# Attention projections of batches 1–7 computed as accumulated PSUM rows, with f2 turned back into columns through DRAM

A Trainium2 kernel in raw Bass, reviewed for correctness before it was run.

## The reference

~~~python
import numpy as np
import jax
import jax.numpy as jnp
def _softmax(x, axis=-1):
    return jax.nn.softmax(x, axis=axis)
def _gelu(x):
    return jax.nn.gelu(x, approximate=True)
def _silu(x):
    return jax.nn.silu(x)
def _sigmoid(x):
    return jax.nn.sigmoid(x)
def _layernorm(x, axis=-1, eps=1e-05):
    m = jnp.mean(x, axis=axis, keepdims=True)
    v = jnp.var(x, axis=axis, keepdims=True)
    return (x - m) / jnp.sqrt(v + eps)
def _scatter_add(tgt, idx, src, axis=0):
    return tgt.at[idx].add(src)
def _segment_sum(src, seg, n):
    return jax.ops.segment_sum(src, seg, n)
kernel_name = 'mk_adj_seq_d2_adj_r2_4c0839'
def setup_inputs(seed: int=0):
    np.random.seed(seed)
    _w = jnp.asarray
    def _rec_inputs():
        import jax
        import jax.numpy as jnp
        _gk = jax.random.key(seed)
        x = -0.0005207 + 1.001 * jax.random.normal(jax.random.fold_in(_gk, 1), (8, 2048, 128), jnp.float32)
        _a = jax.random.bernoulli(jax.random.fold_in(_gk, 2), 0.000976562, (8, 2048, 2048))
        _a = jnp.logical_or(_a, jnp.swapaxes(_a, -1, -2))
        _a = jnp.logical_or(_a, jnp.eye(2048, dtype=bool))
        _af = _a.astype(jnp.float32)
        _af = _af * jax.random.uniform(jax.random.fold_in(_gk, 3), (8, 2048, 2048), jnp.float32, 0.05, 1)
        adj = _af
        return (x, adj)
    x, adj = _rec_inputs()
    def _L0_gnn_setup():
        import jax, jax.numpy as jnp
        import numpy as np
        ALPHA = 0.2
        key = jax.random.key(seed)
        ks = jax.random.split(key, 6)
        B, N, F_IN, F_OUT = (4, 2048, 128, 128)
        return {'input': jax.random.normal(ks[0], (B, N, F_IN), dtype=jnp.float32), 'adj': jax.random.uniform(ks[1], (B, N, N), dtype=jnp.float32), 'W': jax.random.normal(ks[2], (F_IN, F_OUT), dtype=jnp.float32) * (np.sqrt(2.0) / np.sqrt(F_IN)), 'a1': jax.random.normal(ks[3], (F_OUT, 1), dtype=jnp.float32) * 0.1, 'a2': jax.random.normal(ks[4], (F_OUT, 1), dtype=jnp.float32) * 0.1, 'bias': jax.random.normal(ks[5], (N, F_OUT), dtype=jnp.float32) * 0.02}
    _L0_gnn_all = _L0_gnn_setup()
    _L0_gnn_in = {k: v for k, v in _L0_gnn_all.items() if k in ('W', 'a1', 'a2', 'bias')}
    del _L0_gnn_all
    def _L1_gnn_setup():
        import jax, jax.numpy as jnp
        import numpy as np
        BN_EPS = 1e-05
        key = jax.random.key(seed)
        k1, k2, k3, k4 = jax.random.split(key, 4)
        B, N, F = (4, 2048, 128)
        x = jax.random.normal(k1, (B, N, F), dtype=jnp.float32)
        adj = jax.random.uniform(k2, (B, N, N), dtype=jnp.float32)
        W = jax.random.normal(k3, (F, F), dtype=jnp.float32) * (1.0 / np.sqrt(F))
        b = jax.random.normal(k4, (F,), dtype=jnp.float32) * 0.01
        gamma = jnp.ones((F,), dtype=jnp.float32)
        beta = jnp.zeros((F,), dtype=jnp.float32)
        return {'x': x, 'adj': adj, 'W': W, 'b': b, 'gamma': gamma, 'beta': beta}
    _L1_gnn_all = _L1_gnn_setup()
    _L1_gnn_in = {k: v for k, v in _L1_gnn_all.items() if k in ('W', 'b', 'gamma', 'beta')}
    del _L1_gnn_all
    return {'x': x, 'adj': adj, 'L0_gnn_W': _L0_gnn_in['W'], 'L0_gnn_a1': _L0_gnn_in['a1'], 'L0_gnn_a2': _L0_gnn_in['a2'], 'L0_gnn_bias': _L0_gnn_in['bias'], 'L1_gnn_W': _L1_gnn_in['W'], 'L1_gnn_b': _L1_gnn_in['b'], 'L1_gnn_gamma': _L1_gnn_in['gamma'], 'L1_gnn_beta': _L1_gnn_in['beta']}
def reference(x, adj, L0_gnn_W, L0_gnn_a1, L0_gnn_a2, L0_gnn_bias, L1_gnn_W, L1_gnn_b, L1_gnn_gamma, L1_gnn_beta):
    import jax
    import jax.numpy as jnp
    def _L0_gnn_ref(input, adj, W, a1, a2, bias):
        import jax, jax.numpy as jnp
        import numpy as np
        ALPHA = 0.2
        h = jnp.einsum('bnf,fo->bno', input, W)
        f1 = h @ a1
        f2 = h @ a2
        e = f1 + jnp.swapaxes(f2, 1, 2)
        e = jnp.where(e >= 0, e, ALPHA * e)
        attention = jax.nn.softmax(adj * e, axis=1)
        h_prime = jnp.einsum('bij,bjo->bio', attention, h) + bias[None, :, :]
        return h_prime + input
    def _L1_gnn_ref(x, adj, W, b, gamma, beta):
        import jax, jax.numpy as jnp
        import numpy as np
        BN_EPS = 1e-05
        support = jnp.einsum('bnd,df->bnf', x, W) + b
        y = jnp.einsum('bnm,bmf->bnf', adj, support)
        mean = jnp.mean(y, axis=(0, 1))
        var = jnp.mean(jnp.square(y - mean), axis=(0, 1))
        y = (y - mean) * jax.lax.rsqrt(var + BN_EPS) * gamma + beta
        y = jax.nn.relu(y)
        return y + x
    x = _L0_gnn_ref(x, adj, L0_gnn_W, L0_gnn_a1, L0_gnn_a2, L0_gnn_bias)
    x = _L1_gnn_ref(x, adj, L1_gnn_W, L1_gnn_b, L1_gnn_gamma, L1_gnn_beta)
    return x
_drawn_inputs = setup_inputs
def setup_inputs(seed=0):
    import zlib
    import numpy as np
    out = dict(_drawn_inputs(seed))
    spreads = {'L1_gnn_gamma': (1.0, 0.2), 'L1_gnn_beta': (0.0, 0.1)}
    factors = {'L0_gnn_bias': 2.853, 'L1_gnn_b': 8.0}
    for name, (base, spread) in spreads.items():
        noise = np.random.default_rng([zlib.crc32(name.encode()), seed]).standard_normal(out[name].shape)
        drawn = base * np.exp(spread * noise) if base else spread * noise
        out[name] = jnp.asarray(drawn.astype(out[name].dtype))
    for name, factor in factors.items():
        out[name] = (out[name] * factor).astype(out[name].dtype)
    return out
~~~

## The kernel before

This version passed the check below.

~~~python
from contextlib import ExitStack
import concourse.bass as bass
from concourse import mybir
F32 = mybir.dt.float32
F32R = mybir.dt.float32r
ALU = mybir.AluOpType
ACT = mybir.ActivationFunctionType
ALPHA = 0.2
BN_EPS = 1e-5
P = 128
FA1, FA2, FB2 = 2, 0, 1
SCRATCH = 1024
class Batch:
    def __init__(self, n, half, par):
        self.n, self.half, self.par = n, half, par
    def next(self):
        return Batch(self.n + 1, self.half if self.par == 0 else self.half + 1, 1 - self.par)
    def prev(self):
        return Batch(self.n - 1, self.half if self.par == 1 else self.half - 1, 1 - self.par)
def build(nc, adjT, xT, biasT, W, WT, a12, W1, b1, gamma, beta, outT):
    B, F, N = xT.shape
    NT = N // P
    CH = 512
    NC = N // CH
    TC = CH // P
    PRE = 2
    SLOTS = NT + PRE
    LEAD = 3
    ER = 4
    SPLIT = [1, 3, 5, 7, 9, 11, 13, 15]
    WHOLE = [t for t in range(NT) if t not in SPLIT]
    NS = NC * len(SPLIT)
    SIGMA = list(range(PRE, NT - 2)) + [1, NT - 2, NT - 1, 0]
    assert NT % ER == 0 and len(SPLIT) % 2 == 0 and NT - 1 in SPLIT and 0 in WHOLE
    assert F == P and B == 8 and NT == 16 and sorted(SIGMA) == list(range(NT))
    def slot_of(par, t):
        return NT + t if (par and t < PRE) else t
    X_STAGE = {0: slot_of(1, 0), 1: slot_of(1, 1), **{b: NT - B + b for b in range(2, B)}}
    STAGED = set(X_STAGE[b] for b in range(1, B))
    F_STEP = {b: (4 * b - 4) // 3 for b in range(1, B)}
    TURN_STEP = F_STEP[B - 1] + 1
    with ExitStack() as ctx:
        def sb(name, shape, dt=F32):
            return ctx.enter_context(nc.sbuf_tensor(name, shape, dt))
        def sb_two_types(name, name_r, shape):
            place = -(-nc.sbuf_base // 32) * 32
            tensor = sb(name, shape)
            return tensor, nc.alloc_sbuf_tensor_at(name_r, shape, F32R, offset=place)
        def sem(name):
            return ctx.enter_context(nc.semaphore(name))
        f1_rows = nc.dram_tensor("f1_rows", [B, N], F32, kind="Internal").ap()
        xp_dram = nc.dram_tensor("xp_dram", [B, P, N], F32, kind="Internal").ap()
        y_dram = nc.dram_tensor("y_dram", [B, P, N], F32, kind="Internal").ap()
        slots = [sb(f"adj_slot{s}", [P, N]) for s in range(SLOTS)]
        scores, exp_lo = zip(*[sb_two_types(f"scores{e}", f"exp_lo{e}", [P, N]) for e in range(ER)])
        f1_all = [sb("f1_even", [P, N]), sb("f1_odd", [P, N])]
        region = [sb("region_even", [P, N]), sb("region_odd", [P, N])]
        exp_hi = [sb(f"exp_hi{c}", [P, CH], F32R) for c in range(NC)]
        hz, hz_lo = zip(*[sb_two_types(f"hz{e}", f"hz_lo{e}", [P, P]) for e in range(ER)])
        hz_hi = [sb(f"hz_hi{e}", [P, P], F32R) for e in range(2)]
        w_sb = sb("w_sb", [P, P])
        w1_sb = sb("w1_sb", [P, P])
        b1_sb = sb("b1_sb", [P, P])
        a12_sb = sb("a12_sb", [P, 2])
        wa_sb = sb("wa_sb", [P, 3])
        f12 = sb("f12", [P, B, NT, 2])
        mx = sb("mx", [P, ER])
        neg_mx = sb("neg_mx", [P, ER])
        zsum = sb("zsum", [P, ER])
        rz = sb("rz", [P, ER])
        stats = sb("stats", [P, B, NC, 6])
        mv = sb("mv", [P, 2])
        gb = sb("gb", [P, 2])
        eps = sb("eps", [P, 1])
        bn = sb("bn", [P, 4])
        wt_sb = scores[ER - 1][:, 0:P]
        ident = region[1][:, 0:P]
        f1_row = region[1][0:(B - 1) * NT, P:2 * P]
        wa1_cols = region[1][:, 2 * P:3 * P]
        fa1 = region[1][:, 3 * P:3 * P + (B - 1) * NT]
        acc0 = [ctx.enter_context(nc.psum_tensor(f"acc0_{c}", [P, CH], F32)) for c in range(NC)]
        acc1 = [ctx.enter_context(nc.psum_tensor(f"acc1_{c}", [P, CH], F32)) for c in range(NC)]
        slot_loaded = [sem(f"slot_loaded{s}") for s in range(SLOTS)]
        wt_loaded, w_loaded, w1_loaded = sem("wt_loaded"), sem("w_loaded"), sem("w1_loaded")
        a12_loaded, b1_loaded = sem("a12_loaded"), sem("b1_loaded")
        bias_loaded = [sem(f"bias_loaded{c}") for c in range(NC)]
        gb_loaded = sem("gb_loaded")
        f1_stored, f1_loaded = sem("f1_stored"), [sem("f1_loaded_even"), sem("f1_loaded_odd")]
        x0_loaded = [sem(f"x0_loaded{c}") for c in range(NC)]
        x_loaded = [sem(f"x_loaded{c}") for c in range(NC)]
        xp_stored = [sem(f"xp_stored{c}") for c in range(NC)]
        y_stored = [sem(f"y_stored{c}") for c in range(NC)]
        out_stored = sem("out_stored")
        wa_mm, f1_mm, f_mm, f_turned = sem("wa_mm"), sem("f1_mm"), sem("f_mm"), sem("f_turned")
        h_mm, sup_mm = sem("h_mm"), sem("sup_mm")
        whole_used = sem("whole_used")
        split_used = sem("split_used")
        l1_tile, l1_chunk = sem("l1_tile"), sem("l1_chunk")
        f1_out = sem("f1_out")
        hi_done, lo_done = sem("hi_done"), sem("lo_done")
        relu_out, neg_done, exp_done = sem("relu_out"), sem("neg_done"), sem("exp_done")
        h_out, y_out, sqrt_done, relu_done = sem("h_out"), sem("y_out"), sem("sqrt_done"), sem("relu_done")
        wa_out, f_out, row_out = sem("wa_out"), sem("f_out"), sem("row_out")
        leaky_done, score_begun = sem("leaky_done"), sem("score_begun")
        max_done, rz_done = sem("max_done"), sem("rz_done")
        xp_done, sup_out, stats_done = sem("xp_done"), sem("sup_out"), sem("stats_done")
        eps_set, mv_done, bn_done, sum_done = sem("eps_set"), sem("mv_done"), sem("bn_done"), sem("sum_done")
        hz_scaled = sem("hz_scaled")
        ident_set, hz_done, xb_done = sem("ident_set"), sem("hz_done"), sem("xb_done")
        def f_bank(b):
            return acc1[3 * (b % 2)]
        def cols(c):
            return slice(c * CH, (c + 1) * CH)
        def tile_cols(t):
            return slice(t * P, (t + 1) * P)
        def adj_value(bt, t):
            if t == 0:
                return 16 * (bt.half + 1)
            if t < PRE:
                return 16 * (bt.n + 1)
            return 16 * (bt.n + 1 + (t in STAGED))
        def chunk_count(bt, t, c):
            return NS * bt.n + NC * SPLIT.index(t) + c + 1
        def wait_l0(eng, bt, t):
            if t in SPLIT:
                eng.wait_ge(split_used, chunk_count(bt, t, NC - 1))
            else:
                eng.wait_ge(whole_used, len(WHOLE) * bt.n + WHOLE.index(t) + 1)
        def wait_l1(eng, bt, k):
            if k == NT - 1:
                eng.wait_ge(l1_chunk, NC * (bt.n + 1))
            else:
                eng.wait_ge(l1_tile, (NT - 1) * bt.n + k + 1)
        def wait_ring(eng, bt, t):
            if t >= ER:
                wait_l0(eng, bt, t - ER)
            elif not is_first(bt):
                wait_l0(eng, bt.prev(), t - ER + NT)
        def is_first(bt):
            return isinstance(bt.n, int) and bt.n == 0
        def is_last(bt):
            return isinstance(bt.n, int) and bt.n == B - 1
        def steps(eng, step):
            step(Batch(0, 0, 0))
            with eng.Fori(0, (B - 2) // 2) as i:
                step(Batch(2 * i + 1, i, 1))
                step(Batch(2 * i + 2, i + 1, 0))
            step(Batch(B - 1, (B - 1) // 2, 1))
        loads = [(y_dram, b, "y") for b in range(B - 1)]
        order = [x for b in range(B - 1) for x in (("y", b), ("xp", b))] + [("xp", B - 1)]
        places = list(range(PRE)) + [slot_of(1, t) for t in SIGMA]
        home = dict(zip(order, places))
        earlier = {s: 0 for s in range(SLOTS)}
        for b in range(B):
            for t in range(NT):
                earlier[slot_of(b % 2, t)] += 1
        for s in STAGED:
            earlier[s] += 1
        for b in range(2, B):
            earlier[slot_of(b % 2, 1)] += 1
        block = ctx.enter_context(nc.Block())
        @block.sync
        def _(sp):
            def load_adj(bt, t):
                s = slot_of(bt.par, t)
                sp.dma_start(slots[s][:, :], adjT[bt.n, tile_cols(t), :]).then_inc(slot_loaded[s], 16)
            def load_x(b, s):
                sp.dma_start(slots[s][:, :], xT[b]).then_inc(slot_loaded[s], 16)
            def load_residual(bt, c):
                sp.wait_ge(hz_done, NT * bt.n + TC * (c + 1))
                sp.dma_start(region[bt.par][:, cols(c)], xT[bt.n][:, cols(c)]).then_inc(x_loaded[c], 16)
            def load_f1(bt):
                if not (isinstance(bt.n, int) and bt.n < 2):
                    sp.wait_ge(xb_done, NC * (bt.n - 1))
                sp.dma_start(f1_all[bt.par][:, :], f1_rows[bt.n].partition_broadcast(P)).then_inc(f1_loaded[bt.par], 16)
            def load_bias(bt):
                sp.wait_ge(leaky_done, NT * (bt.n + 1))
                for c in range(NC):
                    sp.dma_start(f1_all[bt.par][:, cols(c)], biasT[:, cols(c)]).then_inc(bias_loaded[c], 16)
            def store_xp(bt):
                for c in range(NC):
                    sp.wait_ge(xp_done, NC * bt.n + c + 1)
                    sp.dma_start(xp_dram[bt.n][:, cols(c)], region[bt.par][:, cols(c)]).then_inc(xp_stored[c], 16)
            def step(bt):
                nx = bt.next()
                if is_first(bt):
                    for t in range(1, NT):
                        for b in F_STEP:
                            if max(F_STEP[b], 1) == t:
                                load_x(b, X_STAGE[b])
                        if t in STAGED:
                            sp.wait_ge(f_mm, t - (NT - B) + 2)
                        load_adj(bt, t)
                    sp.wait_ge(row_out, 1)
                    sp.dma_start(f1_rows[1:B].rearrange("b (t p) -> (b t) p", p=P), f1_row).then_inc(f1_stored, 16)
                    sp.wait_ge(f1_stored, 16)
                    load_f1(nx)
                    sp.wait_ge(h_mm, NC)
                    load_adj(nx, 0)
                    for c in range(NC - 1):
                        load_residual(bt, c)
                    load_bias(bt)
                    load_residual(bt, NC - 1)
                else:
                    pv = bt.prev()
                    for k, t in enumerate(SIGMA):
                        wait_l1(sp, pv, k)
                        if t >= PRE:
                            load_adj(bt, t)
                        elif not is_last(bt):
                            if t == 1:
                                load_x(nx.n, slot_of(nx.par, 1))
                            else:
                                load_adj(nx, 0)
                        if k == 11 and not is_last(bt):
                            load_f1(nx)
                        if k == 7:
                            load_residual(bt, 0)
                        if k == 11:
                            load_residual(bt, 1)
                        if k == 14:
                            load_residual(bt, 2)
                        if k == 14:
                            load_bias(bt)
                    load_residual(bt, 3)
                    for c in range(NC):
                        sp.wait_ge(y_out, NC * pv.n + c + 1)
                        sp.dma_start(y_dram[pv.n][:, cols(c)], region[pv.par][:, cols(c)]).then_inc(y_stored[c], 16)
                store_xp(bt)
                if not is_last(bt):
                    sp.wait_ge(h_mm, NC * (nx.n + 1))
                    load_adj(nx, 1)
            sp.dma_start(wt_sb[:, :], WT).then_inc(wt_loaded, 16)
            sp.dma_start(a12_sb[:, :], a12).then_inc(a12_loaded, 16)
            for c in range(NC):
                sp.dma_start(slots[X_STAGE[0]][:, cols(c)], xT[0][:, cols(c)]).then_inc(x0_loaded[c], 16)
            sp.dma_start(w_sb[:, :], W).then_inc(w_loaded, 16)
            load_adj(Batch(0, 0, 0), 0)
            sp.dma_start(w1_sb[:, :], W1).then_inc(w1_loaded, 16)
            sp.dma_start(b1_sb[:, :], b1.partition_broadcast(P)).then_inc(b1_loaded, 16)
            sp.dma_start(gb[:, 0:1], gamma).then_inc(gb_loaded, 16)
            sp.dma_start(gb[:, 1:2], beta).then_inc(gb_loaded, 16)
            steps(sp, step)
            for c in range(NC):
                sp.wait_ge(y_stored[c], 16 * (B - 1))
                sp.wait_ge(xp_stored[c], 16 * B)
            for n, (what, b) in enumerate(order):
                if n >= PRE:
                    wait_l1(sp, Batch(B - 1, (B - 1) // 2, 1), n - PRE)
                s = home[what, b]
                src = y_dram if what == "y" else xp_dram
                sp.dma_start(slots[s][:, :], src[b]).then_inc(slot_loaded[s], 16)
            for b in [B - 1, *range(B - 1)]:
                n = 0 if b == B - 1 else b + 1
                sp.wait_ge(sum_done, n + 1)
                sp.dma_start(outT[b], slots[home["xp", b]][:, :]).then_inc(out_stored, 16)
            sp.wait_ge(out_stored, 16 * B)
        @block.tensor
        def _(pe):
            def f_columns(b, tiles, bank):
                if b > 0:
                    pe.wait_ge(slot_loaded[X_STAGE[b]], 16)
                    pe.wait_ge(f_out, b)
                for t in tiles:
                    mm = pe.matmul(bank[:, 3 * t:3 * t + 3], slots[X_STAGE[b]][:, tile_cols(t)], wa_sb[:, :],
                                   start=True, stop=True)
                mm.then_inc(f_mm, 1)
            def turn_f1():
                pe.wait_ge(f_out, B + 1)
                pe.wait_ge(ident_set, 2)
                pe.transpose(acc1[1][0:(B - 1) * NT, 0:P], fa1, ident[:, :]).then_inc(f_turned, 1)
            def make_h(bt, x, banks, c):
                if not isinstance(bt.n, int) or bt.n >= 2:
                    pe.wait_ge(y_out, NC * (bt.n - 2) + c + 1)
                for q in range(TC):
                    mm = pe.matmul(banks[c][:, tile_cols(q)], x[:, tile_cols(TC * c + q)], w_sb[:, :],
                                   start=True, stop=True)
                mm.then_inc(h_mm, 1)
            def wait_acc0(bt, t, c):
                if t == 0 and is_first(bt):
                    pe.wait_ge(h_out, c + 1)
                elif t == 0:
                    pe.wait_ge(sup_out, NC * (bt.n - 1) + c + 1)
            def layer0(bt, t):
                e = t % ER
                pe.wait_ge(exp_done, NT * bt.n + t + 1)
                pe.wait_ge(hz_done, NT * bt.n + t + 1)
                for c in range(NC):
                    wait_acc0(bt, t, c)
                    mm = pe.matmul(acc0[c][:, :], hz[e][:, :], scores[e][:, cols(c)],
                                   start=(t == 0), stop=(t == NT - 1))
                    if t in SPLIT:
                        mm.then_inc(split_used, 1)
                if t in WHOLE:
                    mm.then_inc(whole_used, 1)
            def layer0_split(bt, t):
                e, m = t % ER, SPLIT.index(t)
                pe.wait_ge(hz_done, NT * bt.n + t + 1)
                for c in range(NC):
                    pe.wait_ge(lo_done, chunk_count(bt.prev(), t, c))
                    pe.matmul(acc0[c][:, :], hz_lo[e][:, :], exp_hi[c][:, :], start=False, stop=False)
                    pe.matmul(acc0[c][:, :], hz_hi[m % 2][:, :], exp_hi[c][:, :], start=False, stop=False)
                    pe.matmul(acc0[c][:, :], hz_hi[m % 2][:, :], exp_lo[e][:, cols(c)], start=False,
                              stop=(t == NT - 1)).then_inc(split_used, 1)
            def make_support(bt, c):
                pe.wait_ge(xp_done, NC * bt.n + c + 1)
                for q in range(TC):
                    mm = pe.matmul(acc0[c][:, tile_cols(q)], region[bt.par][:, tile_cols(TC * c + q)], w1_sb[:, :],
                                   start=True, stop=True)
                mm.then_inc(sup_mm, 1)
            def layer1(bt, k, last=False):
                t = SIGMA[k]
                if k == 0 or t % TC == 0:
                    pe.wait_ge(sup_out, NC * bt.n + t // TC + 1)
                for c in range(NC):
                    if k == 0 and not last:
                        pe.wait_ge(h_out, NC * (bt.n + 1) + c + 1)
                    elif k == 0:
                        pe.wait_ge(y_out, NC * (bt.n - 1) + c + 1)
                    mm = pe.matmul(acc1[c][:, :], region[bt.par][:, tile_cols(t)],
                                   slots[slot_of(bt.par, t)][:, cols(c)], start=(k == 0), stop=(k == NT - 1))
                    if k == NT - 1:
                        mm.then_inc(l1_chunk, 1)
                if k < NT - 1:
                    mm.then_inc(l1_tile, 1)
            def step(bt):
                nx = bt.next()
                ahead = 0
                for t in range(NT):
                    if is_first(bt):
                        for b in F_STEP:
                            if F_STEP[b] == t:
                                f_columns(b, range(NT), f_bank(b))
                        if t == TURN_STEP:
                            turn_f1()
                    else:
                        while ahead < min(t + (LEAD if t > 0 else LEAD - 1), NT):
                            layer1(bt.prev(), ahead)
                            ahead += 1
                    if t in SPLIT and not is_first(bt):
                        layer0_split(bt, t)
                    else:
                        layer0(bt, t)
                if is_first(bt):
                    pe.wait_ge(row_out, 1)
                    pe.wait_ge(slot_loaded[X_STAGE[1]], 16)
                elif not is_last(bt):
                    pe.wait_ge(slot_loaded[slot_of(nx.par, 1)], 16 * nx.n)
                for c in range(NC):
                    if not is_last(bt):
                        make_h(nx, slots[slot_of(nx.par, 1)], acc1, c)
                    make_support(bt, c)
            pe.wait_ge(wt_loaded, 16)
            pe.wait_ge(a12_loaded, 16)
            pe.matmul(acc1[2][:, 0:2], wt_sb, a12_sb[:, :], start=True, stop=True).then_inc(wa_mm, 1)
            pe.wait_ge(wa_out, 4)
            for c in range(NC):
                pe.wait_ge(x0_loaded[c], 16)
                if c == 0:
                    f_columns(0, [0], f_bank(1))
                pe.matmul(acc0[c][:, :], wa1_cols, slots[X_STAGE[0]][:, cols(c)], start=True, stop=True)\
                    .then_inc(f1_mm, 1)
            f_columns(0, range(1, NT), f_bank(0))
            pe.wait_ge(w_loaded, 16)
            for c in range(NC):
                pe.wait_ge(f1_out, c + 1)
                make_h(Batch(0, 0, 0), slots[X_STAGE[0]], acc0, c)
            pe.wait_ge(w1_loaded, 16)
            steps(pe, step)
            for k in range(NT):
                layer1(Batch(B - 1, (B - 1) // 2, 1), k, last=True)
        @block.scalar
        def _(act):
            def positive_part(bt, t):
                if t == 0 and not is_first(bt):
                    act.wait_ge(f1_loaded[bt.par], 16 * (bt.half + bt.par))
                if t == 0 and is_first(bt):
                    act.wait_ge(f_out, 1)
                if t == 1 and is_first(bt):
                    act.wait_ge(f_out, 2)
                wait_ring(act, bt, t)
                act.activation(scores[t % ER][:, :], f1_all[bt.par][:, :], ACT.Relu, scale=(1 - ALPHA) / ALPHA,
                               bias=f12[:, bt.n, t, FB2:FB2 + 1]).then_inc(relu_out, 1)
            def exp(bt, t):
                e = t % ER
                act.wait_ge(max_done, NT * bt.n + t + 1)
                act.mul(neg_mx[:, e:e + 1], mx[:, e:e + 1], -1.0).then_inc(neg_done, 1)
                act.wait_ge(neg_done, NT * bt.n + t + 1)
                act.activation(scores[e][:, :], scores[e][:, :], ACT.Exp, bias=neg_mx[:, e:e + 1],
                               accum_out=zsum[:, e:e + 1]).then_inc(exp_done, 1)
            def exp_high(bt, t):
                e, m = t % ER, SPLIT.index(t)
                act.wait_ge(exp_done, NT * bt.n + t + 1)
                for c in range(NC):
                    act.wait_ge(split_used, NS * bt.n + NC * (m - 1) + c + 1)
                    act.copy(exp_hi[c][:, :], scores[e][:, cols(c)]).then_inc(hi_done, 1)
            def h_from_psum(bt, banks):
                for c in range(NC):
                    act.wait_ge(h_mm, NC * bt.n + c + 1)
                    if not isinstance(bt.n, int) or bt.n >= 2:
                        act.wait_ge(y_stored[c], 16 * (bt.n - 1))
                        act.wait_ge(stats_done, NC * (bt.n - 2) + c + 1)
                    elif bt.n == 1 and c == 0:
                        act.wait_ge(f1_stored, 16)
                    act.copy(region[bt.par][:, cols(c)], banks[c][:, :]).then_inc(h_out, 1)
            def y_from_psum(bt):
                wait_l1(act, bt, NT - 1)
                for c in range(NC):
                    act.copy(region[bt.par][:, cols(c)], acc1[c][:, :]).then_inc(y_out, 1)
            def step(bt):
                nx = bt.next()
                for t in range(NT):
                    exp(bt, t)
                    if t + 2 < NT:
                        positive_part(bt, t + 2)
                    elif t + (1 if is_first(bt) else 2) == NT and not is_last(bt):
                        positive_part(nx, 0)
                    if t in SPLIT and not is_first(bt):
                        exp_high(bt, t)
                if not is_first(bt):
                    y_from_psum(bt.prev())
                if not is_last(bt):
                    positive_part(nx, 1)
                    h_from_psum(nx, acc1)
            first = Batch(0, 0, 0)
            for c in range(NC):
                act.wait_ge(f1_mm, c + 1)
                act.copy(f1_all[0][:, cols(c)], acc0[c][:, :]).then_inc(f1_out, 1)
            act.wait_ge(f1_out, NC)
            positive_part(first, 0)
            positive_part(first, 1)
            h_from_psum(first, acc0)
            steps(act, step)
            y_from_psum(Batch(B - 1, (B - 1) // 2, 1))
            act.wait_ge(mv_done, 1)
            act.wait_ge(eps_set, 1)
            act.activation(bn[:, 0:1], mv[:, 1:2], ACT.Sqrt, bias=eps[:, 0:1]).then_inc(sqrt_done, 1)
            act.wait_ge(bn_done, 4)
            for b in [B - 1, *range(B - 1)]:
                if b == B - 1:
                    y = region[b % 2]
                else:
                    s = home["y", b]
                    act.wait_ge(slot_loaded[s], 16 * (earlier[s] + 1))
                    y = slots[s]
                act.activation(y[:, :], y[:, :], ACT.Relu, scale=bn[:, 2:3], bias=bn[:, 3:4]).then_inc(relu_done, 1)
        @block.vector
        def _(dve):
            def f_from_psum(b):
                dve.wait_ge(f_mm, b + 2)
                f = f_bank(b)[:, 0:3 * NT].rearrange("p (t k) -> p t k", k=3)
                if b > 0:
                    dve.tensor_copy(fa1[:, (b - 1) * NT:b * NT], f[:, :, FA1])
                tiles = slice(0 if b else 1, NT)
                dve.tensor_copy(f12[:, b, tiles, :], f[:, tiles, 0:2]).then_inc(f_out, 1)
            def rows_from_psum():
                dve.wait_ge(f_turned, 1)
                dve.tensor_copy(f1_row, acc1[1][0:(B - 1) * NT, 0:P]).then_inc(row_out, 1)
            def leaky(bt, t):
                e = t % ER
                dve.wait_ge(relu_out, NT * bt.n + t + 1)
                dve.scalar_tensor_tensor(out=scores[e][:, :], in0=scores[e][:, :], scalar=f12[:, bt.n, t, FA2:FA2 + 1],
                                         in1=f1_all[bt.par][:, :], op0=ALU.add, op1=ALU.add).then_inc(leaky_done, 1)
            def score(bt, t):
                e, s = t % ER, slot_of(bt.par, t)
                dve.wait_ge(leaky_done, NT * bt.n + t + 1)
                dve.wait_ge(slot_loaded[s], adj_value(bt, t))
                dve.sem_inc(score_begun, 1)
                dve.tensor_tensor_reduce(scores[e][:, :], scores[e][:, :], slots[s][:, :], 1.0, NEG_BIG,
                                         ALU.mult, ALU.max, mx[:, e:e + 1]).then_inc(max_done, 1)
            def recip(bt, t):
                e = t % ER
                dve.wait_ge(exp_done, NT * bt.n + t + 1)
                wait_hz(bt, t)
                dve.reciprocal(rz[:, e:e + 1], zsum[:, e:e + 1]).then_inc(rz_done, 1)
            def wait_hz(bt, t):
                if not (is_first(bt) and t < ER):
                    dve.wait_ge(hz_done, NT * bt.n + t - ER + 1)
            def exp_low(bt, t):
                e, m = t % ER, SPLIT.index(t)
                for c in range(NC):
                    dve.wait_ge(hi_done, chunk_count(bt.prev(), t, c))
                    dve.tensor_tensor(exp_lo[e][:, cols(c)], scores[e][:, cols(c)], exp_hi[c][:, :].bitcast(F32),
                                      ALU.subtract).then_inc(lo_done, 1)
            def y_stats(bt):
                for c in range(NC):
                    dve.wait_ge(y_out, NC * bt.n + c + 1)
                    dve.bn_stats(stats[:, bt.n, c, :], region[bt.par][:, cols(c)]).then_inc(stats_done, 1)
            def make_xp(bt, c):
                dve.wait_ge(split_used, chunk_count(bt, NT - 1, c))
                dve.wait_ge(xb_done, NC * bt.n + c + 1)
                dve.tensor_tensor(region[bt.par][:, cols(c)], acc0[c][:, :], region[bt.par][:, cols(c)],
                                  ALU.add).then_inc(xp_done, 1)
            def support_from_psum(bt, c):
                dve.wait_ge(sup_mm, NC * bt.n + c + 1)
                dve.wait_ge(xp_stored[c], 16 * (bt.n + 1))
                dve.tensor_tensor(region[bt.par][:, cols(c)].rearrange("p (t f) -> p t f", f=P),
                                  acc0[c][:, :].rearrange("p (t f) -> p t f", f=P),
                                  b1_sb[:, :].unsqueeze(1).to_broadcast([P, TC, P]), ALU.add).then_inc(sup_out, 1)
            def step(bt):
                nx = bt.next()
                for t in range(NT):
                    if t > 0 or is_first(bt):
                        score(bt, t)
                    if t - 1 in SPLIT and not is_first(bt):
                        exp_low(bt, t - 1)
                    if t + 1 < NT:
                        leaky(bt, t + 1)
                    elif not is_first(bt) and not is_last(bt):
                        leaky(nx, 0)
                    if t > 0 or is_first(bt):
                        recip(bt, t)
                    if is_first(bt):
                        for b in F_STEP:
                            if F_STEP[b] + 2 == t:
                                f_from_psum(b)
                        if t == TURN_STEP + 2:
                            rows_from_psum()
                if is_first(bt):
                    leaky(nx, 0)
                else:
                    exp_low(bt, NT - 1)
                if not is_first(bt):
                    y_stats(bt.prev())
                for c in range(NC):
                    make_xp(bt, c)
                if not is_last(bt):
                    score(nx, 0)
                for c in range(NC):
                    support_from_psum(bt, c)
                if not is_last(bt):
                    recip(nx, 0)
            dve.memset(eps[:, :], BN_EPS).then_inc(eps_set, 1)
            dve.wait_ge(wa_mm, 1)
            dve.tensor_scalar(wa_sb[:, FA1:FA1 + 1], acc1[2][:, 0:1], ALPHA, None, ALU.mult).then_inc(wa_out, 1)
            dve.tensor_scalar(wa_sb[:, FA2:FA2 + 1], acc1[2][:, 1:2], ALPHA, None, ALU.mult).then_inc(wa_out, 1)
            dve.tensor_scalar(wa_sb[:, FB2:FB2 + 1], acc1[2][:, 1:2], 1 - ALPHA, None, ALU.mult).then_inc(wa_out, 1)
            dve.wait_ge(wa_out, 3)
            dve.tensor_copy(wa1_cols, wa_sb[:, FA1:FA1 + 1].to_broadcast([P, P])).then_inc(wa_out, 1)
            dve.wait_ge(f_mm, 1)
            dve.tensor_copy(f12[:, 0, 0, :], f_bank(1)[:, 0:2]).then_inc(f_out, 1)
            leaky(Batch(0, 0, 0), 0)
            f_from_psum(0)
            dve.wait_ge(b1_loaded, 16)
            steps(dve, step)
            y_stats(Batch(B - 1, (B - 1) // 2, 1))
            dve.wait_ge(stats_done, NC * B)
            dve.bn_aggr(mv[:, :], stats[:, :, :, :].rearrange("p b c s -> p (b c s)")).then_inc(mv_done, 1)
            dve.wait_ge(gb_loaded, 32)
            dve.wait_ge(sqrt_done, 1)
            dve.reciprocal(bn[:, 1:2], bn[:, 0:1]).then_inc(bn_done, 1)
            dve.wait_ge(bn_done, 1)
            dve.tensor_tensor(bn[:, 2:3], gb[:, 0:1], bn[:, 1:2], ALU.mult).then_inc(bn_done, 1)
            dve.wait_ge(bn_done, 2)
            dve.tensor_tensor(bn[:, 0:1], mv[:, 0:1], bn[:, 2:3], ALU.mult).then_inc(bn_done, 1)
            dve.wait_ge(bn_done, 3)
            dve.tensor_tensor(bn[:, 3:4], gb[:, 1:2], bn[:, 0:1], ALU.subtract).then_inc(bn_done, 1)
            for n, b in enumerate([B - 1, *range(B - 1)]):
                s = home["xp", b]
                y = region[b % 2] if b == B - 1 else slots[home["y", b]]
                dve.wait_ge(slot_loaded[s], 16 * (earlier[s] + 1))
                dve.wait_ge(relu_done, n + 1)
                dve.tensor_tensor(slots[s][:, :], slots[s][:, :], y[:, :], ALU.add).then_inc(sum_done, 1)
        @block.gpsimd
        def _(pool):
            def scale_h(bt, t):
                e = t % ER
                pool.wait_ge(rz_done, NT * bt.n + t + 1)
                if t % TC == 0:
                    pool.wait_ge(h_out, NC * bt.n + t // TC + 1)
                wait_ring(pool, bt, t)
                scaled = pool.tensor_tensor(hz[e][:, :], region[bt.par][:, tile_cols(t)],
                                            rz[:, e:e + 1].to_broadcast([P, P]), ALU.mult)
                if t in WHOLE or is_first(bt):
                    scaled.then_inc(hz_done, 1)
                    return
                scaled.then_inc(hz_scaled, 1)
                m = SPLIT.index(t)
                pool.wait_ge(split_used, NS * bt.n + NC * (m - 1))
                pool.tensor_tensor(hz_hi[m % 2][:, :], region[bt.par][:, tile_cols(t)],
                                   rz[:, e:e + 1].to_broadcast([P, P]), ALU.mult).then_inc(hz_scaled, 1)
                pool.wait_ge(hz_scaled, 2 * (len(SPLIT) * (bt.n - 1) + m + 1))
                pool.tensor_tensor(hz_lo[e][:, :], hz[e][:, :], hz_hi[m % 2][:, :].bitcast(F32),
                                   ALU.subtract).then_inc(hz_done, 1)
            def add_bias(bt, c):
                pool.wait_ge(x_loaded[c], 16 * (bt.n + 1))
                pool.wait_ge(bias_loaded[c], 16 * (bt.n + 1))
                pool.tensor_tensor(region[bt.par][:, cols(c)], region[bt.par][:, cols(c)],
                                   f1_all[bt.par][:, cols(c)], ALU.add).then_inc(xb_done, 1)
            def step(bt):
                for t in range(NT):
                    scale_h(bt, t)
                    if t == NT - 2 and not is_first(bt):
                        add_bias(bt, 0)
                        add_bias(bt, 1)
                for c in range(0 if is_first(bt) else 2, NC):
                    add_bias(bt, c)
            pool.memset(ident[:, :], 0.0).then_inc(ident_set, 1)
            pool.wait_ge(ident_set, 1)
            pool.affine_select(out=ident[:, :], in_=ident[:, :], compare_op=ALU.not_equal, fill=1.0,
                               base=0, pattern=[[-1, P]], channel_multiplier=1).then_inc(ident_set, 1)
            steps(pool, step)
NEG_BIG = -3.4028234663852886e38
def kernel(x, adj, L0_gnn_W, L0_gnn_a1, L0_gnn_a2, L0_gnn_bias, L1_gnn_W, L1_gnn_b, L1_gnn_gamma, L1_gnn_beta):
    import numpy as np
    import concourse.bacc as bacc
    from concourse.bass_utils import run_bass_kernel_spmd
    def lay(a):
        return np.ascontiguousarray(a)
    x, adj, W = np.asarray(x), np.asarray(adj), np.asarray(L0_gnn_W)
    arrays = {
        "adjT": lay(adj.transpose(0, 2, 1)),
        "xT": lay(x.transpose(0, 2, 1)),
        "biasT": lay(np.asarray(L0_gnn_bias).T),
        "W": lay(W),
        "WT": lay(W.T),
        "a12": lay(np.concatenate([np.asarray(L0_gnn_a1), np.asarray(L0_gnn_a2)], axis=1)),
        "W1": lay(L1_gnn_W),
        "b1": lay(L1_gnn_b),
        "gamma": lay(np.asarray(L1_gnn_gamma).reshape(-1, 1)),
        "beta": lay(np.asarray(L1_gnn_beta).reshape(-1, 1)),
    }
    nc = bacc.Bacc("TRN2", target_bir_lowering=False, num_devices=1, dynamic_dma_scratch_size=SCRATCH)
    args = [nc.dram_tensor(name, a.shape, F32, kind="ExternalInput").ap() for name, a in arrays.items()]
    out = nc.dram_tensor("outT", arrays["xT"].shape, F32, kind="ExternalOutput").ap()
    build(nc, *args, out)
    r = run_bass_kernel_spmd(nc, [arrays], core_ids=[0])
    return np.ascontiguousarray(np.asarray(r.results[0]["outT"]).transpose(0, 2, 1))
~~~

## The change

The change replaces the per-tile three-column matmuls that produced f1 and f2 for batches 1–7 with wide matmuls. For each batch a 14-column stationary block, zero except for that batch's f1 and f2 columns, is accumulated into rows 0–13 of the four `acc1` banks. ScalarE evacuates the rows once and they are stored to DRAM. Each f1 row is then broadcast per batch as before, while the f2 rows are reloaded as a 112×128 grid and transposed by one PE instruction into the `f12` columns. This cuts PE instructions and VectorE evacuations during batch 0.

~~~diff
--- before.py
+++ after.py
@@ -37,9 +37,10 @@
         return NT + t if (par and t < PRE) else t
     X_STAGE = {0: slot_of(1, 0), 1: slot_of(1, 1), **{b: NT - B + b for b in range(2, B)}}
     STAGED = set(X_STAGE[b] for b in range(1, B))
     F_STEP = {b: (4 * b - 4) // 3 for b in range(1, B)}
-    TURN_STEP = F_STEP[B - 1] + 1
+    ROWS_STEP, TURN_STEP = F_STEP[B - 1] + 2, NT - 3
+    NF = 2 * (B - 1)
     with ExitStack() as ctx:
         def sb(name, shape, dt=F32):
             return ctx.enter_context(nc.sbuf_tensor(name, shape, dt))
         def sb_two_types(name, name_r, shape):
@@ -47,9 +48,9 @@
             tensor = sb(name, shape)
             return tensor, nc.alloc_sbuf_tensor_at(name_r, shape, F32R, offset=place)
         def sem(name):
             return ctx.enter_context(nc.semaphore(name))
-        f1_rows = nc.dram_tensor("f1_rows", [B, N], F32, kind="Internal").ap()
+        f_rows = nc.dram_tensor("f_rows", [NF, N], F32, kind="Internal").ap()
         xp_dram = nc.dram_tensor("xp_dram", [B, P, N], F32, kind="Internal").ap()
         y_dram = nc.dram_tensor("y_dram", [B, P, N], F32, kind="Internal").ap()
         slots = [sb(f"adj_slot{s}", [P, N]) for s in range(SLOTS)]
         scores, exp_lo = zip(*[sb_two_types(f"scores{e}", f"exp_lo{e}", [P, N]) for e in range(ER)])
@@ -74,19 +75,21 @@
         eps = sb("eps", [P, 1])
         bn = sb("bn", [P, 4])
         wt_sb = scores[ER - 1][:, 0:P]
         ident = region[1][:, 0:P]
-        f1_row = region[1][0:(B - 1) * NT, P:2 * P]
+        f2_grid = region[1][0:(B - 1) * NT, P:2 * P]
         wa1_cols = region[1][:, 2 * P:3 * P]
-        fa1 = region[1][:, 3 * P:3 * P + (B - 1) * NT]
+        wa_rows = region[1][:, 3 * P:3 * P + (B - 1) * (NF + 1)]
+        f_sb = f1_all[1][0:NF, :]
         acc0 = [ctx.enter_context(nc.psum_tensor(f"acc0_{c}", [P, CH], F32)) for c in range(NC)]
         acc1 = [ctx.enter_context(nc.psum_tensor(f"acc1_{c}", [P, CH], F32)) for c in range(NC)]
         slot_loaded = [sem(f"slot_loaded{s}") for s in range(SLOTS)]
         wt_loaded, w_loaded, w1_loaded = sem("wt_loaded"), sem("w_loaded"), sem("w1_loaded")
         a12_loaded, b1_loaded = sem("a12_loaded"), sem("b1_loaded")
         bias_loaded = [sem(f"bias_loaded{c}") for c in range(NC)]
         gb_loaded = sem("gb_loaded")
-        f1_stored, f1_loaded = sem("f1_stored"), [sem("f1_loaded_even"), sem("f1_loaded_odd")]
+        f2_loaded = sem("f2_loaded")
+        f_stored, f1_loaded = sem("f_stored"), [sem("f1_loaded_even"), sem("f1_loaded_odd")]
         x0_loaded = [sem(f"x0_loaded{c}") for c in range(NC)]
         x_loaded = [sem(f"x_loaded{c}") for c in range(NC)]
         xp_stored = [sem(f"xp_stored{c}") for c in range(NC)]
         y_stored = [sem(f"y_stored{c}") for c in range(NC)]
@@ -95,21 +98,19 @@
         h_mm, sup_mm = sem("h_mm"), sem("sup_mm")
         whole_used = sem("whole_used")
         split_used = sem("split_used")
         l1_tile, l1_chunk = sem("l1_tile"), sem("l1_chunk")
-        f1_out = sem("f1_out")
+        f1_out, row_out = sem("f1_out"), sem("row_out")
         hi_done, lo_done = sem("hi_done"), sem("lo_done")
         relu_out, neg_done, exp_done = sem("relu_out"), sem("neg_done"), sem("exp_done")
         h_out, y_out, sqrt_done, relu_done = sem("h_out"), sem("y_out"), sem("sqrt_done"), sem("relu_done")
-        wa_out, f_out, row_out = sem("wa_out"), sem("f_out"), sem("row_out")
+        wa_out, f_out = sem("wa_out"), sem("f_out")
         leaky_done, score_begun = sem("leaky_done"), sem("score_begun")
         max_done, rz_done = sem("max_done"), sem("rz_done")
         xp_done, sup_out, stats_done = sem("xp_done"), sem("sup_out"), sem("stats_done")
         eps_set, mv_done, bn_done, sum_done = sem("eps_set"), sem("mv_done"), sem("bn_done"), sem("sum_done")
         hz_scaled = sem("hz_scaled")
         ident_set, hz_done, xb_done = sem("ident_set"), sem("hz_done"), sem("xb_done")
-        def f_bank(b):
-            return acc1[3 * (b % 2)]
         def cols(c):
             return slice(c * CH, (c + 1) * CH)
         def tile_cols(t):
             return slice(t * P, (t + 1) * P)
@@ -171,9 +172,9 @@
                 sp.dma_start(region[bt.par][:, cols(c)], xT[bt.n][:, cols(c)]).then_inc(x_loaded[c], 16)
             def load_f1(bt):
                 if not (isinstance(bt.n, int) and bt.n < 2):
                     sp.wait_ge(xb_done, NC * (bt.n - 1))
-                sp.dma_start(f1_all[bt.par][:, :], f1_rows[bt.n].partition_broadcast(P)).then_inc(f1_loaded[bt.par], 16)
+                sp.dma_start(f1_all[bt.par][:, :], f_rows[bt.n - 1].partition_broadcast(P)).then_inc(f1_loaded[bt.par], 16)
             def load_bias(bt):
                 sp.wait_ge(leaky_done, NT * (bt.n + 1))
                 for c in range(NC):
                     sp.dma_start(f1_all[bt.par][:, cols(c)], biasT[:, cols(c)]).then_inc(bias_loaded[c], 16)
@@ -190,11 +191,12 @@
                                 load_x(b, X_STAGE[b])
                         if t in STAGED:
                             sp.wait_ge(f_mm, t - (NT - B) + 2)
                         load_adj(bt, t)
-                    sp.wait_ge(row_out, 1)
-                    sp.dma_start(f1_rows[1:B].rearrange("b (t p) -> (b t) p", p=P), f1_row).then_inc(f1_stored, 16)
-                    sp.wait_ge(f1_stored, 16)
+                    sp.wait_ge(row_out, NC)
+                    sp.dma_start(f_rows, f_sb).then_inc(f_stored, 16)
+                    sp.wait_ge(f_stored, 16)
+                    sp.dma_start(f2_grid, f_rows[B - 1:NF].rearrange("b (t p) -> (b t) p", p=P)).then_inc(f2_loaded, 16)
                     load_f1(nx)
                     sp.wait_ge(h_mm, NC)
                     load_adj(nx, 0)
                     for c in range(NC - 1):
@@ -256,20 +258,28 @@
                 sp.dma_start(outT[b], slots[home["xp", b]][:, :]).then_inc(out_stored, 16)
             sp.wait_ge(out_stored, 16 * B)
         @block.tensor
         def _(pe):
-            def f_columns(b, tiles, bank):
-                if b > 0:
-                    pe.wait_ge(slot_loaded[X_STAGE[b]], 16)
-                    pe.wait_ge(f_out, b)
+            def f_columns(tiles, bank):
                 for t in tiles:
-                    mm = pe.matmul(bank[:, 3 * t:3 * t + 3], slots[X_STAGE[b]][:, tile_cols(t)], wa_sb[:, :],
+                    mm = pe.matmul(bank[:, 3 * t:3 * t + 3], slots[X_STAGE[0]][:, tile_cols(t)], wa_sb[:, :],
                                    start=True, stop=True)
                 mm.then_inc(f_mm, 1)
-            def turn_f1():
-                pe.wait_ge(f_out, B + 1)
+            def rows_of_f(b):
+                pe.wait_ge(slot_loaded[X_STAGE[b]], 16)
+                if b == 1:
+                    pe.wait_ge(f_out, 2)
+                    pe.wait_ge(wa_out, 7)
+                for c in range(NC):
+                    mm = pe.matmul(acc1[c][0:NF, :], wa_rows[:, (b - 1) * NF:b * NF], slots[X_STAGE[b]][:, cols(c)],
+                                   start=(b == 1), stop=(b == B - 1))
+                mm.then_inc(f_mm, 1)
+            def turn_f2():
+                pe.wait_ge(row_out, NC)
                 pe.wait_ge(ident_set, 2)
-                pe.transpose(acc1[1][0:(B - 1) * NT, 0:P], fa1, ident[:, :]).then_inc(f_turned, 1)
+                pe.wait_ge(f2_loaded, 16)
+                pe.transpose(acc1[0][:, 0:(B - 1) * NT], f2_grid, ident[0:(B - 1) * NT, 0:(B - 1) * NT])\
+                    .then_inc(f_turned, 1)
             def make_h(bt, x, banks, c):
                 if not isinstance(bt.n, int) or bt.n >= 2:
                     pe.wait_ge(y_out, NC * (bt.n - 2) + c + 1)
                 for q in range(TC):
@@ -329,11 +339,11 @@
                 for t in range(NT):
                     if is_first(bt):
                         for b in F_STEP:
                             if F_STEP[b] == t:
-                                f_columns(b, range(NT), f_bank(b))
+                                rows_of_f(b)
                         if t == TURN_STEP:
-                            turn_f1()
+                            turn_f2()
                     else:
                         while ahead < min(t + (LEAD if t > 0 else LEAD - 1), NT):
                             layer1(bt.prev(), ahead)
                             ahead += 1
@@ -341,9 +351,9 @@
                         layer0_split(bt, t)
                     else:
                         layer0(bt, t)
                 if is_first(bt):
-                    pe.wait_ge(row_out, 1)
+                    pe.wait_ge(f_out, 4)
                     pe.wait_ge(slot_loaded[X_STAGE[1]], 16)
                 elif not is_last(bt):
                     pe.wait_ge(slot_loaded[slot_of(nx.par, 1)], 16 * nx.n)
                 for c in range(NC):
@@ -356,12 +366,12 @@
             pe.wait_ge(wa_out, 4)
             for c in range(NC):
                 pe.wait_ge(x0_loaded[c], 16)
                 if c == 0:
-                    f_columns(0, [0], f_bank(1))
+                    f_columns([0], acc1[3])
                 pe.matmul(acc0[c][:, :], wa1_cols, slots[X_STAGE[0]][:, cols(c)], start=True, stop=True)\
                     .then_inc(f1_mm, 1)
-            f_columns(0, range(1, NT), f_bank(0))
+            f_columns(range(1, NT), acc1[0])
             pe.wait_ge(w_loaded, 16)
             for c in range(NC):
                 pe.wait_ge(f1_out, c + 1)
                 make_h(Batch(0, 0, 0), slots[X_STAGE[0]], acc0, c)
@@ -375,8 +385,10 @@
                 if t == 0 and not is_first(bt):
                     act.wait_ge(f1_loaded[bt.par], 16 * (bt.half + bt.par))
                 if t == 0 and is_first(bt):
                     act.wait_ge(f_out, 1)
+                if t == 0 and isinstance(bt.n, int) and bt.n == 1:
+                    act.wait_ge(f_out, 4)
                 if t == 1 and is_first(bt):
                     act.wait_ge(f_out, 2)
                 wait_ring(act, bt, t)
                 act.activation(scores[t % ER][:, :], f1_all[bt.par][:, :], ACT.Relu, scale=(1 - ALPHA) / ALPHA,
@@ -400,9 +412,9 @@
                     if not isinstance(bt.n, int) or bt.n >= 2:
                         act.wait_ge(y_stored[c], 16 * (bt.n - 1))
                         act.wait_ge(stats_done, NC * (bt.n - 2) + c + 1)
                     elif bt.n == 1 and c == 0:
-                        act.wait_ge(f1_stored, 16)
+                        act.wait_ge(f_turned, 1)
                     act.copy(region[bt.par][:, cols(c)], banks[c][:, :]).then_inc(h_out, 1)
             def y_from_psum(bt):
                 wait_l1(act, bt, NT - 1)
                 for c in range(NC):
@@ -412,8 +424,14 @@
                 for t in range(NT):
                     exp(bt, t)
                     if t + 2 < NT:
                         positive_part(bt, t + 2)
+                    if is_first(bt) and t == ROWS_STEP:
+                        act.wait_ge(f_mm, B + 1)
+                        for c in range(NC):
+                            act.copy(f_sb[:, cols(c)], acc1[c][0:NF, :]).then_inc(row_out, 1)
+                    if t + 2 < NT:
+                        pass
                     elif t + (1 if is_first(bt) else 2) == NT and not is_last(bt):
                         positive_part(nx, 0)
                     if t in SPLIT and not is_first(bt):
                         exp_high(bt, t)
@@ -445,18 +463,13 @@
                     y = slots[s]
                 act.activation(y[:, :], y[:, :], ACT.Relu, scale=bn[:, 2:3], bias=bn[:, 3:4]).then_inc(relu_done, 1)
         @block.vector
         def _(dve):
-            def f_from_psum(b):
-                dve.wait_ge(f_mm, b + 2)
-                f = f_bank(b)[:, 0:3 * NT].rearrange("p (t k) -> p t k", k=3)
-                if b > 0:
-                    dve.tensor_copy(fa1[:, (b - 1) * NT:b * NT], f[:, :, FA1])
-                tiles = slice(0 if b else 1, NT)
-                dve.tensor_copy(f12[:, b, tiles, :], f[:, tiles, 0:2]).then_inc(f_out, 1)
-            def rows_from_psum():
+            def f_from_psum():
                 dve.wait_ge(f_turned, 1)
-                dve.tensor_copy(f1_row, acc1[1][0:(B - 1) * NT, 0:P]).then_inc(row_out, 1)
+                f2 = acc1[0][:, 0:(B - 1) * NT].rearrange("p (b t) -> p b t", t=NT)
+                dve.tensor_copy(f12[:, 1:B, :, FA2], f2).then_inc(f_out, 1)
+                dve.tensor_scalar(f12[:, 1:B, :, FB2], f2, (1 - ALPHA) / ALPHA, None, ALU.mult).then_inc(f_out, 1)
             def leaky(bt, t):
                 e = t % ER
                 dve.wait_ge(relu_out, NT * bt.n + t + 1)
                 dve.scalar_tensor_tensor(out=scores[e][:, :], in0=scores[e][:, :], scalar=f12[:, bt.n, t, FA2:FA2 + 1],
@@ -509,14 +522,10 @@
                     elif not is_first(bt) and not is_last(bt):
                         leaky(nx, 0)
                     if t > 0 or is_first(bt):
                         recip(bt, t)
-                    if is_first(bt):
-                        for b in F_STEP:
-                            if F_STEP[b] + 2 == t:
-                                f_from_psum(b)
-                        if t == TURN_STEP + 2:
-                            rows_from_psum()
+                    if is_first(bt) and t == TURN_STEP + 1:
+                        f_from_psum()
                 if is_first(bt):
                     leaky(nx, 0)
                 else:
                     exp_low(bt, NT - 1)
@@ -537,11 +546,18 @@
             dve.tensor_scalar(wa_sb[:, FB2:FB2 + 1], acc1[2][:, 1:2], 1 - ALPHA, None, ALU.mult).then_inc(wa_out, 1)
             dve.wait_ge(wa_out, 3)
             dve.tensor_copy(wa1_cols, wa_sb[:, FA1:FA1 + 1].to_broadcast([P, P])).then_inc(wa_out, 1)
             dve.wait_ge(f_mm, 1)
-            dve.tensor_copy(f12[:, 0, 0, :], f_bank(1)[:, 0:2]).then_inc(f_out, 1)
+            dve.tensor_copy(f12[:, 0, 0, :], acc1[3][:, 0:2]).then_inc(f_out, 1)
             leaky(Batch(0, 0, 0), 0)
-            f_from_psum(0)
+            dve.wait_ge(f_mm, 2)
+            dve.tensor_copy(f12[:, 0, 1:NT, :],
+                            acc1[0][:, 0:3 * NT].rearrange("p (t k) -> p t k", k=3)[:, 1:NT, 0:2]).then_inc(f_out, 1)
+            dve.memset(wa_rows, 0.0).then_inc(wa_out, 1)
+            dve.wait_ge(wa_out, 5)
+            own = wa_rows.rearrange("p (b k) -> p b k", k=NF + 1)
+            dve.tensor_copy(own[:, :, 0], wa_sb[:, FA1:FA1 + 1].to_broadcast([P, B - 1])).then_inc(wa_out, 1)
+            dve.tensor_copy(own[:, :, B - 1], wa_sb[:, FA2:FA2 + 1].to_broadcast([P, B - 1])).then_inc(wa_out, 1)
             dve.wait_ge(b1_loaded, 16)
             steps(dve, step)
             y_stats(Batch(B - 1, (B - 1) // 2, 1))
             dve.wait_ge(stats_done, NC * B)
~~~

## The check

The check is the build for the chip, then a run in the instruction-level simulator with its race detector on. The run must end, and the outputs must be finite and agree with the reference within bounds. The ways it can end:

A. it passes
B. a data race: two accesses to the same memory (SBUF, PSUM or DRAM) that nothing orders, a PSUM bank conflict among them
C. a semaphore race: a wait that different increments can meet, or an increment or clear that is not ordered with a wait and can change what the wait sees
D. deadlock or hang: instructions wait on each other for ever, whether the build finds the cycle, the simulator stops, or the run times out
E. NaN or inf turns up in an output or on the way
F. wrong values: finite, but they differ from the reference by more than the check allows
G. a read of memory that was never written or still holds another tile's data, or an access out of bounds
H. the build refuses the kernel: no space, an operand or instruction that the hardware rules do not allow, or a check of the builder such as low-precision accumulation
I. the chip stops the program with an error

## The review, before the run

Constants used below: NT=16, NC=4, B=8, NF=14, ROWS_STEP=10, TURN_STEP=13. F_STEP is 0,1,2,4,5,6,8 for batches 1–7.

**Stationary layout.** `own` views 105 columns as 7×15.
- Entry (j,0) is column 15j, which is column j of the slice starting at 14j. Entry (j,7) lands on column 7+j.
- Batch b therefore feeds rows b−1 (αf1) and 6+b (αf2) and adds exact zeros elsewhere. The highest column used is 97, inside the last slice.
- The memset reaches `wa_out` 5 and VectorE waits for it. The two copies give 6 and 7, and PE waits for 7.

**acc1 banks in batch 0.**
- `acc1[2]` (wa) is read before `wa_out` 3. `acc1[3]` and `acc1[0]` are emptied at `f_out` 1 and 2.
- `rows_of_f(1)` waits `f_out` 2 and `wa_out` 7 before its `start=True`. No other matmul writes these banks until b=7, so the accumulate bits survive.
- ScalarE reads after `f_mm` 9, which equals 2+7 increments.
- The transpose into `acc1[0]` waits `row_out` 4, and VectorE reads it after `f_turned`.
- `make_h` for batch 1 waits `f_out` 4, the second of the two VectorE reads. Banks 1–3 are covered by the `row_out` wait earlier in PE order.

**Staged x slots.** SP waits `f_mm` ≥ t−6 before overwriting slot t=10..15. `rows_of_f(t-8)` brings the count to exactly t−6, and its increment sits on the last of the four in-order matmuls.

**f_sb inside `f1_all[1]`.** ScalarE is its first writer. SP waits `row_out` 4, stores, then waits `f_stored` 16. Only then does it issue the grid load and `load_f1`, which overwrites the buffer. This closes both the DRAM read-after-write and the overwrite of `f_sb`.

**region[1] scratch.** `ident`, `f2_grid`, `wa1_cols` and `wa_rows` occupy columns 0–488, all inside chunk 0. ScalarE's batch-1 h copy now waits `f_turned` at c==0. PE has by then waited `f2_loaded`, `ident_set` and `wa_out`, and has read every one of these buffers in order. The old `f1_stored` wait is not needed, because the store no longer reads region[1].

**f12.** f1 can now arrive before f2 is ready, and the new `act.wait_ge(f_out, 4)` for n==1, t==0 covers that. VectorE's own later reads follow `relu_out`, which follows that wait.

**Deadlock.**
- PE at step 13 waits for `f2_loaded`. That needs SP past its loads (`f_mm` 9, from PE step 8) and the ScalarE copies at t=10.
- Those copies come after `exp(10)` and `positive_part(12)`. The latter's ring wait needs only PE step 8.
- VectorE waits `f_turned` after `recip(14)`, which needs `exp_done` 15 and `hz_done` 11. Neither depends on PE step 13 or later.
- ScalarE's `f_out` 4 wait follows `exp(15)`. That in turn needs `score(15)`, issued after `f_from_psum`. There is no cycle.

**Shapes.** The transpose takes [112,128] with a 112×112 identity and gives [128,112], viewed as 7×16, which matches `f12[:, 1:B, :, FA2]`. Row (b−1)·16+t of the grid is tile t of batch b. `f_rows[bt.n - 1]` stays within 0..6, and the same index arithmetic already works in `y_dram[pv.n]`.

**Numerics.** FB2 = 4·αf2 = 0.8·f2, as before. The zero columns multiply finite x, and fp32 is kept throughout.

**Leftovers.** No use of `f_bank`, `fa1`, `f1_row`, `f1_rows` or `f1_stored` remains. One semaphore is added.

**Least trust.** Two pairs of VectorE writes interleave by stride with no wait between them: `own[:, :, 0]` with `own[:, :, B - 1]`, and the FA2 with the FB2 writes of `f12`. They share no byte, so only a detector that compares bounding ranges would object. The long ROWS → DRAM → TURN chain comes next, and every link in it has a wait.

Chances: A 86%, B 5%, C 1%, D 2%, E 1%, F 2%, G 1%, H 2%, I 0%.

Forecast: A

## The result

The version passed the check.

## Why

The pass shows that this build and this simulated run met every part of the check. Which line carries each hazard is read from the code. Every slip below is not run.

**One accumulation over seven batches.** `rows_of_f` adds into rows 0–13 of each `acc1` bank with `start=(b == 1)`. The entries of `own` sit at columns 15j and 15j+7 of `wa_rows`, so batch b fills only rows b−1 and b+6 and adds zeros elsewhere. No other matmul enters `acc1` between b=1 and b=7. Had every batch started its own group, each would have overwritten all 14 rows, and only batch 7's two would remain. Had `own` used a stride of `NF`, every batch would have landed on the same two rows.

**First use of the banks.** `pe.wait_ge(f_out, 2)` puts VectorE's start-up reads of `acc1[3]` and `acc1[0]` before the new group. `pe.wait_ge(wa_out, 7)` counts four start-up writes, the memset and two copies. Waiting for 5 would let PE read `wa_rows` while the copies still write it.

**Counts.** `f_mm` reaches 2 at start-up and 2+b after batch b. ScalarE's `act.wait_ge(f_mm, B + 1)` is therefore met after batch 7. SP's `t - (NT - B) + 2` gives 4 to 9 for t=10 to 15, exactly when the x staged in that slot has been read.

**Store and reload.** `sp.wait_ge(f_stored, 16)` stands before both the grid load and `load_f1`. Without it the grid load could read `f_rows` before the data landed, and `load_f1` could overwrite `f_sb` while the store reads it. The Trainium skill, page "DMA: Bandwidth & Descriptors", says sharing a queue does not order two DMAs. `pe.wait_ge(f2_loaded, 16)` then orders the transpose behind the load.

**Where the steps are placed.**
- ScalarE blocks for `f_mm` 9 at t=10. PE reaches that count at step 8, after `layer0(7)`, which needs `exp(7)`. Blocking at t=6 or earlier would close a cycle.
- PE turns at step 13. ScalarE's copies follow `positive_part(12)`, whose ring wait needs `layer0(8)`. Turning at step 8 or earlier would close a cycle.
- VectorE waits for `f_turned` at the end of t=14. PE must first finish `layer0(12)`, which needs `score(12)` and `recip(12)`. A wait at the end of t=11 would close a cycle.

**Reuse after the turn.** `make_h` for batch 1 overwrites `acc1[0]` behind `pe.wait_ge(f_out, 4)`, the second of VectorE's two reads. ScalarE's overwrite of the scratch in `region[1]` waits for `f_turned`. It also waits for `h_mm` 5, which PE raises after the transpose, so this edge is covered twice. The wait for `f_out` 4 in `positive_part` likewise has a second chain behind it: `exp(15)` needs `score(15)`, which VectorE issues after `f_from_psum`.

**Values.** Transposing [112,128] gives [128,112], and column (b−1)·16+t is tile t of batch b. `FB2` is αf2 times (1−α)/α, which is (1−α)f2.

The evidence does not settle which of the doubled waits the race detector needs, how large the error is against its bound, or whether the change is faster.

## On a chip

Not run on a chip. By the Trainium skill, page "PSUM — Partial Sum Buffer", written-bits on trn2 act per 32-partition quadrant and column, so the 14-row group also marks rows 14–31; in the code this is harmless, because nothing reads those rows, and no accumulating matmul names them, before a later write with `start=True` or the transpose. The pass gives no timing for the longer store, reload and transpose chain that PE waits on at step 13.

## The review in hindsight

The forecast of A was right. The deciding step was "There is no cycle": the review placed `rows_of_f(7)` at PE step 8, the ScalarE copies at t=10, the turn at step 13 and the VectorE wait after `recip(14)`, then followed each wait back to work issued earlier. Together with the counts (`f_mm` 9, `wa_out` 7, `row_out` 4, `f_out` 4) this covered the new handshakes.

Its place of least trust was the pairs of interleaved strided VectorE writes in `own` and `f12`. They share no byte, and the run with the race detector on raised nothing against them.

One point could have been sharper. The review says the new wait "covers that" for `f12` and treats the `f_turned` wait as the guard of `region[1]`, without saying that each edge also has a second cover: it names the chain through `score(15)` in its deadlock argument alone, and it does not mention `h_mm` there. That changes no conclusion. It also did not say how far each step could move before a cycle closes, which is the margin the constants `ROWS_STEP` and `TURN_STEP` depend on.

## What to carry to other kernels

When a change moves work to a fixed step of several in-order engines, write down for each blocking wait which earlier steps of the other engines it needs, and how many steps it could move before a cycle closes. When several producers add into one PSUM bank in a group opened with `start=True`, check in each 32-partition quadrant they write that the first of their matmuls there, and no other, has the start, that nothing else clears the written-bits there before the last of them or writes their columns before they are read, and that the zero padding puts each producer in its own rows. When a buffer goes out to DRAM and comes back, look for a wait on the store's completion before both the reload and the buffer's next writer; sharing a DMA queue does not order the reload behind the store.
